# A change to a kernel

A Trainium2 kernel in raw Bass. Each change is traced through the code before it is run; then its result is given, and at the end why.

## The inputs

From the reference program:

~~~python
kernel_name = 'mk_hybrid_d1_jaxref_r8_7be352'
~~~

The reference program's inputs, by name, type and shape:

~~~text
L0_attn_a_x: float32 [2, 512, 256]
L0_attn_a_qkv: float32 [256, 768]
L0_attn_a_o_proj: float32 [256, 256]
L0_attn_a_gamma: float32 [256]
L0_attn_a_beta: float32 [256]
L0_attn_b_D_param: float32 [256]
L0_attn_b_log_dt: float32 [256]
L0_attn_b_A_real_log: float32 [256, 8]
L0_attn_b_A_imag: float32 [256, 8]
L0_attn_b_C_re: float32 [256, 8]
L0_attn_b_C_im: float32 [256, 8]
L0_ffn_gate_w: float32 [256, 768]
L0_ffn_up_w: float32 [256, 768]
L0_ffn_down_w: float32 [768, 256]
L0_ffn_gate_scale: float32 [768]
L0_ffn_up_scale: float32 [768]
L0_ffn_down_scale: float32 [256]
~~~

## The kernel

This version passes the check below. Parts that the changes do not touch are left out, as marked.

~~~python
from contextlib import ExitStack
import numpy as np
import concourse.bass as bass
from concourse import mybir
F32 = mybir.dt.float32
F16 = mybir.dt.float16
BF16 = mybir.dt.bfloat16
U32 = mybir.dt.uint32
I32 = mybir.dt.int32
ALU = mybir.AluOpType
ACT = mybir.ActivationFunctionType
AX_X = mybir.AxisListType.X
P = 128
EPS = 1e-5
MASKED = -3.0e38
WARM_UP = 14
ROUND = 1.5 * 2.0**23
FP8_LARGEST = 464.0
LOG2E = float(np.float32(np.log2(np.e)))
LN2_HI = 0.693145751953125
LN2_LO = float(np.log(2.0) - LN2_HI)
TWO_PI = [6.28125, 0.0019340515136718750, float(2 * np.pi - 6.28125 - 0.0019340515136718750)]
PI_BELOW = float(np.nextafter(np.float32(np.pi), np.float32(0)))
def hybrid_layer(nc, x, qkv, o_proj, gamma, beta, d_param, log_dt, a_real_log, a_imag, c_re, c_im,
                 gate_w, up_w, down_w, gate_scale, up_scale, down_scale, out):
    B, S, H = x.shape
    KEY = qkv.shape[1] // 3
    I = gate_w.shape[1]
    N = a_imag.shape[1]
    T = S // P
    C = H // P
    M = I // P
    K = B * T
    HN = C * N
    assert KEY == H and C == 2 and T == 4 and B == 2 and H * 2 == 512
    ctx = ExitStack()
    with ctx:
        def sb(name, shape, dt=F32):
            return ctx.enter_context(nc.sbuf_tensor(name, shape, dt))
        def sem(name):
            return ctx.enter_context(nc.semaphore(name))
# ... lines 42 to 72 left out
        largest = sb("largest", [P, 4])
        beyond = sb("beyond", [P, 4])
        down_scale_all = sb("down_scale_all", [P, H])
        ident = sb("ident", [P, P])
# ... lines 77 to 85 left out
        scale_rows = sb("scale_rows", [2 * M, P])
        scales = sb("scales", [P, 2 * M])
        gate_scales, up_scales = scales[:, 0:M], scales[:, M:2 * M]
        stats = sb("stats", [P, 4, K, 6])
        mean_var = sb("mean_var", [P, 4, K, 2])
        var_eps = sb("var_eps", [P, 5, K])
        rstd = sb("rstd", [P, 5, K])
        one_rstd = sb("one_rstd", [P, K])
        mean_rstd = sb("mean_rstd", [P, 4, K])
        neg_mean_rstd = sb("neg_mean_rstd", [P, 4, K])
        bound = sb("bound", [P, 8, M])
        up_scales_fit = sb("up_scales_fit", [P, M])
        h_head = sb("h_head", [P, C, S], F16)
        h_tail = sb("h_tail", [P, C, S], F16)
        silu_table = sb("silu_table", [P, 1])
        gated = sb("gated", [P, 2, S])
        FUSED = 4
        fused = sb("fused", [P, FUSED, S])
        f_head = sb("f_head", [P, M, S], F16)
        f_tail = sb("f_tail", [P, M, S], F16)
        s4d_in = sb("s4d_in", [P, 4, HN])
        e_in = sb("e_in", [P, HN + C])
        s4d = sb("s4d", [P, 40, HN + C])
        two_k = sb("two_k", [P, HN + C], I32)
        taps = sb("taps", [P, 2, C])
        taps_all = sb("taps_all", [P, 2, H])
        x_lag = sb("x_lag", [P, T, H])
        x2_lag = sb("x2_lag", [P, T, H])
        psum = ctx.enter_context(nc.psum_tensor("psum", [P, 8, 512], F32))
        taps_dram = nc.dram_tensor("taps_dram", (2, H), F32)
        x_loaded = [sem(f"x_loaded{n}") for n in range(K // 2)]
        q_loaded, k_loaded, v_loaded, wo_loaded = sem("q_loaded"), sem("k_loaded"), sem("v_loaded"), sem("wo_loaded")
        params_loaded, scales_loaded = sem("params_loaded"), sem("scales_loaded")
        a_loaded, c_loaded = sem("a_loaded"), sem("c_loaded")
        w_loaded = [sem("gate_loaded"), sem("up_loaded"), sem("down_loaded")]
        down_scale_loaded = sem("down_scale_loaded")
        taps_stored, taps_loaded, out_stored = sem("taps_stored"), sem("taps_loaded"), sem("out_stored")
        pool_step = sem("pool_step")
        ident_ready, consts_ready = sem("ident_ready"), sem("consts_ready")
        params_turned, params_ready = sem("params_turned"), sem("params_ready")
        scales_turned, scales_ready = sem("scales_turned"), sem("scales_ready")
        dve_step = sem("dve_step")
        stats_ready = [sem(f"stats_ready{n}") for n in range(4)]
        rstd_ready = [sem(f"rstd_ready{n}") for n in range(4)]
        shift_ready = [None] + [sem(f"shift_ready{n}") for n in (1, 2, 3)]
        z2_ready = sem("z2_ready")
        z_ready, z_turned = sem("z_ready"), sem("z_turned")
        xn_by_act, xn_by_dve = sem("xn_by_act"), sem("xn_by_dve")
        w_turned_pe, w_turned_ready = sem("w_turned_pe"), sem("w_turned_ready")
        wqk_made, wvo_made, wqk_ready, wvo_ready = sem("wqk_made"), sem("wvo_made"), sem("wqk_ready"), sem("wvo_ready")
        g_made, g_by_act, g_by_dve = sem("g_made"), sem("g_by_act"), sem("g_by_dve")
        v_made, v_by_act, v_by_dve = sem("v_made"), sem("v_by_act"), sem("v_by_dve")
        x_plus_ready = sem("x_plus_ready")
        scores_made, max_ready, probs_ready = sem("scores_made"), sem("max_ready"), sem("probs_ready")
        probs_turned, probs_cols_ready = sem("probs_turned"), sem("probs_cols_ready")
        attn_made, x1_ready = sem("attn_made"), sem("x1_ready")
        squares_ready, norms_made, norms_read = sem("squares_ready"), sem("norms_made"), sem("norms_read")
        x_plus_scales_ready = sem("x_plus_scales_ready")
        beyond_ready, beyond_summed = sem("beyond_ready"), sem("beyond_summed")
        fit_ready, bound_squared, bound_ready = sem("fit_ready"), sem("bound_squared"), sem("bound_ready")
        grid_ready, gate_up_ready, down_ready = sem("grid_ready"), sem("gate_up_ready"), sem("down_ready")
        h_ready = [sem("h_first_ready"), sem("h_second_ready")]
        h_turned, h_head_ready, h_tail_ready = sem("h_turned"), sem("h_head_ready"), sem("h_tail_ready")
        gate_made, up_made, gated_ready = sem("gate_made"), sem("up_made"), sem("gated_ready")
        fused_ready, f_head_ready = sem("fused_ready"), sem("f_head_ready")
        f_tail_by_pool, f_tail_by_dve = sem("f_tail_by_pool"), sem("f_tail_by_dve")
        down_made, down_read = sem("down_made"), sem("down_read")
        x2_by_pool, x2_by_dve, x3_ready, lag_ready, x4_by_pool, x4_by_dve = sem("x2_by_pool"), sem("x2_by_dve"), sem("x3_ready"), sem("lag_ready"), sem("x4_by_pool"), sem("x4_by_dve")
        tanh_in, tanh_out, trig_in, trig_out, magnitude_ready, taps_ready = sem("tanh_in"), sem("tanh_out"), sem("trig_in"), sem("trig_out"), sem("magnitude_ready"), sem("taps_ready")
        POOL_TAILS = (1, 3, 4)
        DVE_TAILS = tuple(m for m in range(M) if m not in POOL_TAILS)
        BANK_WT, BANK_WQK, BANK_WVO, BANK_PARAMS, BANK_SCALES, BANK_NORMS = [4, 5, 3], 2, 3, 7, 4, 5
        BANK_Z = [[0, 1], [4, 5]]
        BANK_G = [[6, 7], [0, 1]]
        BANK_V = [[2, 3], [4, 5]]
        BANK_S, BANK_PT, BANK_O = [6, 7], [2, 3], [0, 1]
        raws = (gate_raw, up_raw, down_raw)
        def flat(tensor):
            return tensor[:].rearrange("p c n -> p (c n)")
        BANK_H, BANK_GATE, BANK_UP, BANK_DOWN = [4, 5], [6, 2], [7, 3], [0, 1]
        x_tiles = x.rearrange("b (t p) h -> p (b t) h", p=P)
        out_tiles = out.rearrange("b (t p) h -> p (b t) h", p=P)
        tile_of = [(b, t) for b in range(B) for t in range(T)]
        block = ctx.enter_context(nc.Block())
        @block.sync
        def _(sp):
            def load_x(n):
                sp.dma_start(x_in[:, 2 * n:2 * n + 2, :], x_tiles[:, 2 * n:2 * n + 2, :]).then_inc(x_loaded[n], 16)
            def load_chunks(to, array, loaded):
                sp.dma_start(to, array.rearrange("(c p) n -> p c n", p=P)).then_inc(loaded, 16)
            def load_rows(to, vectors, loaded):
                at = 0
                for vector in vectors:
                    n = vector.shape[0] // P
                    sp.dma_start(to[at:at + n, :], vector.rearrange("(m p) -> m p", p=P)).then_inc(loaded, 16)
                    at += n
            load_x(0)
            load_chunks(qkv_sb[:, :, 0:KEY], qkv[:, 0:KEY], q_loaded)
            load_x(1)
            load_chunks(qkv_sb[:, :, KEY:2 * KEY], qkv[:, KEY:2 * KEY], k_loaded)
            load_rows(param_rows, (gamma, beta, log_dt, d_param), params_loaded)
            load_chunks(qkv_sb[:, :, 2 * KEY:], qkv[:, 2 * KEY:], v_loaded)
            load_x(2)
            load_x(3)
            load_chunks(wo_sb[:], o_proj, wo_loaded)
            load_rows(scale_rows, (gate_scale, up_scale), scales_loaded)
            load_chunks(gate_raw[:], gate_w, w_loaded[0])
            load_chunks(up_raw[:], up_w, w_loaded[1])
            load_chunks(down_raw[:], down_w, w_loaded[2])
            sp.dma_start(down_scale_all[:], down_scale.partition_broadcast(P)).then_inc(down_scale_loaded, 16)
            sp.wait_ge(taps_ready, 1)
            with nc.allow_non_contiguous_dma(reason="256 taps, one per partition"):
                for k in range(2):
                    sp.dma_start(taps_dram.ap()[k].rearrange("(c p) -> p c", p=P), taps[:, k, :]).then_inc(taps_stored, 16)
            sp.wait_ge(taps_stored, 32)
            sp.dma_start(taps_all[:], taps_dram.ap().partition_broadcast(P)).then_inc(taps_loaded, 16)
            def store(tiles):
                sp.dma_start(out_tiles[:, tiles, :], x4[:, tiles, :]).then_inc(out_stored, 16)
# ... lines 204 to 212 left out
        def _(pool):
            count = [0]
            def step(ins):
                count[0] += 1
                ins.then_inc(pool_step, 1)
                pool.wait_ge(pool_step, count[0])
# ... lines 219 to 222 left out
            def load_s4d(n, array, loaded):
                pool.dma_start(s4d_in[:, n, :].rearrange("p (c n) -> p c n", c=C),
                               array.rearrange("(c p) n -> p c n", p=P)).then_inc(loaded, 16)
            load_s4d(0, a_real_log, a_loaded)
            load_s4d(1, a_imag, a_loaded)
            def inverse_std(n, k, count=1, twice=False, negative_mean=False):
                pool.wait_ge(stats_ready[n], k + count)
                factor, eps = (1.0 + EPS, EPS * EPS) if twice else (1.0, EPS)
# ... lines 231 to 240 left out
            def mark(ins):
                count[0] += 1
                ins.then_inc(pool_step, 1)
            def settle():
                pool.wait_ge(pool_step, count[0])
            at = lambda n: s4d[:, n, 0:HN]
            omega, cr, ci, decay = s4d_in[:, 1, :], s4d_in[:, 2, :], s4d_in[:, 3, :], at(7)
            def product(n, left, right, op=ALU.mult):
                mark(pool.tensor_tensor(at(n), left, right, op))
# ... lines 250 to 289 left out
            def taps_end():
                parts = [s4d[:, n, 0:HN].rearrange("p (c n) -> p c n", c=C) for n in (33, 37)]
                width = N
                while width > 1:
                    width //= 2
                    for part in parts:
                        mark(pool.tensor_tensor(part[:, :, 0:width], part[:, :, 0:width], part[:, :, width:2 * width], ALU.add))
                    settle()
                mark(pool.tensor_scalar(s4d[:, 38, 0:C], parts[0][:, :, 0], 2.0, 1.0, ALU.mult, ALU.mult))
                settle()
                pool.tensor_tensor(taps[:, 0, :], s4d[:, 38, 0:C], d_params, ALU.add)
                pool.tensor_scalar(taps[:, 1, :], parts[1][:, :, 0], 2.0, 1.0, ALU.mult, ALU.mult).then_inc(taps_ready, 1)
            for k in range(0, K, 2):
                inverse_std(0, k, 2, twice=True)
                if k == T - 2:
                    load_s4d(2, c_re, c_loaded)
# ... lines 306 to 334 left out
            for part in pieces:
                mark(pool.tensor_tensor(flat(down_q)[:, part], flat(down_raw)[:, part], grid[2][:, part], ALU.subtract))
            inverse_std(1, 0, 2, negative_mean=True)
            pool.wait_ge(bound_squared, 1)
            pool.tensor_tensor(bound[:, 4, :], bound[:, 3, :], pos_half[:], ALU.pow).then_inc(bound_ready, 1)
            taps_begin()
            inverse_std(1, 2, 2, negative_mean=True)
            pool.wait_ge(fit_ready, 1)
            for m in range(M):
                pool.tensor_scalar(down16[:, m, :], down_q[:, m, :], bound[:, 6, m:m + 1], 1.0, ALU.mult,
                                   ALU.mult).then_inc(down_ready, 1)
            inverse_std(1, T, 2, negative_mean=True)
            taps_middle()
            inverse_std(1, T + 2, 2, negative_mean=True)
            taps_end()
            def tail(n, m):
                pool.wait_ge(f_head_ready, M * n + m + 1)
                pool.tensor_tensor(f_tail[:, m, :], fused[:, m % FUSED, :], f_head[:, m, :],
                                   ALU.subtract).then_inc(f_tail_by_pool, 1)
            def residual(n, new, old, tiles, ready):
                for k in tiles:
                    pool.wait_ge(down_read, K * n + k + 1)
                    pool.tensor_tensor(new[:, k, :], scaled_down[:, k, :], old[:, k, :], ALU.add).then_inc(ready, 1)
            def lag_tap():
                pool.wait_ge(taps_loaded, 16)
                for t in range(T):
                    pool.wait_ge(z2_ready, t + 1)
                    mark(pool.tensor_tensor(x_lag[:, t, :], x_lag[:, t, :], taps_all[:, 1, :], ALU.mult))
            def add_lag(t):
                pool.tensor_tensor(x2_lag[:, t, :], x2[:, T + t, :], x_lag[:, t, :], ALU.add).then_inc(lag_ready, 1)
            for n in range(2 * B):
                first = T * (n - 1)
                if n in (1, 2):
# ... lines 368 to 376 left out
                    if n == 2:
                        add_lag(2)
                        add_lag(3)
                        tail(n, POOL_TAILS[0])
                    inverse_std(3, first, 2, negative_mean=True)
                    tail(n, POOL_TAILS[1])
                    inverse_std(3, first + 2, 2)
# ... lines 384 to 394 left out
        def _(act):
            def turned(w):
                act.wait_ge(w_turned_pe, w + 1)
                act.activation(w_turned[:, w, :, :].rearrange("p c n -> p (c n)"), psum[:, BANK_WT[w], :],
                               ACT.Copy).then_inc(w_turned_ready, 1)
            def xn_chunk(b):
                act.wait_ge(params_ready, 1)
                act.wait_ge(z_turned, C * b + 1)
                act.activation(xn_cols[:, b, 0, :], psum[:, BANK_Z[b][0], :], ACT.Identity, scale=gammas[:, 0:1],
                               bias=betas[:, 0:1]).then_inc(xn_by_act, 1)
            def g_part(b):
                act.wait_ge(g_made, C * b + 1)
                act.activation(g_cols[:, b, 0, :], psum[:, BANK_G[b][0], :], ACT.Copy,
                               scale=float(KEY) ** -0.5).then_inc(g_by_act, 1)
            def v_part(b):
                act.wait_ge(v_made, 2 * b + 1)
                act.activation(v_rows[:, b, 0:2, :].rearrange("p t n -> p (t n)"), psum[:, BANK_V[b][0], :],
                               ACT.Copy).then_inc(v_by_act, 1)
            turned(0)
            turned(1)
            xn_chunk(0)
            act.wait_ge(wqk_made, 1)
            act.activation(wqk[:].rearrange("p c n -> p (c n)"), psum[:, BANK_WQK, :], ACT.Copy).then_inc(wqk_ready, 1)
            act.wait_ge(tanh_in, 1)
            act.activation(s4d[:, 3, :], s4d[:, 2, :], ACT.Tanh, scale=0.5).then_inc(tanh_out, 1)
            turned(2)
            g_part(0)
            act.wait_ge(wvo_made, 1)
            act.activation(wvo[:].rearrange("p c n -> p (c n)"), psum[:, BANK_WVO, :], ACT.Copy).then_inc(wvo_ready, 1)
            xn_chunk(1)
            act.wait_ge(trig_in, 1)
# ... lines 426 to 429 left out
            act.wait_ge(scales_turned, 1)
            act.activation(scales[:], psum[:, BANK_SCALES, 0:2 * M], ACT.Copy).then_inc(scales_ready, 1)
            def square_weights(w):
                act.wait_ge(w_loaded[w], 16)
                act.activation(square[w][:], flat(raws[w]), ACT.Square).then_inc(squares_ready, 1)
            def add_norm(k):
                act.wait_ge(x_plus_scales_ready, 1)
                act.activation(x_plus[:, k, :], x_in[:, k, :], ACT.Identity, scale=one_rstd[:, k:k + 1],
                               bias=neg_mean_rstd[:, 0, k:k + 1]).then_inc(x_plus_ready, 1)
            def normalise(n, k, source):
                b, t = tile_of[k]
                act.wait_ge(shift_ready[n], k + 1 if n == 1 else 2 * b + t + 1)
                act.activation(h_rows[:, k % T, :], source[:, k, :], ACT.Identity, scale=rstd[:, n, k:k + 1],
                               bias=neg_mean_rstd[:, n, k:k + 1]).then_inc(h_ready[t // 2], 1)
            def exp_scores(k):
                W = P * (k % T + 1)
                act.wait_ge(max_ready, k + 1)
                if k >= 2:
                    act.wait_ge(probs_turned, k - 1)
                act.activation(probs[:, k % 2, 0:W], psum[:, BANK_S[k % 2], 0:W], ACT.Exp,
                               bias=neg_max[:, k:k + 1], accum_out=row_sum[:, k:k + 1]).then_inc(probs_ready, 1)
            def copy_probs(k):
                W = P * (k % T + 1)
                act.wait_ge(probs_turned, k + 1)
                if k >= 2:
                    act.wait_ge(attn_made, k - 1)
                act.activation(probs_cols[:, k % 2, 0:W], psum[:, BANK_PT[k % 2], 0:W],
                               ACT.Copy).then_inc(probs_cols_ready, 1)
            def copy_h(n):
                for c in range(C):
                    act.wait_ge(h_turned, C * n + c + 1)
                    act.activation(h_head[:, c, :], psum[:, BANK_H[c], :], ACT.Copy).then_inc(h_head_ready, 1)
            square_weights(0)
            exp_scores(0)
# ... lines 464 to 481 left out
            def gate(n, m):
                act.wait_ge(gate_made, M * n + m + 1)
                act.activation(gated[:, m % 2, :], psum[:, BANK_GATE[m % 2], :], ACT.Silu,
                               scale=gate_scales[:, m:m + 1]).then_inc(gated_ready, 1)
            for n in range(2 * B):
# ... lines 487 to 489 left out
                for m in range(M):
# ... lines 491 to 493 left out
                    act.activation(f_head[:, m, :], fused[:, m % FUSED, :], ACT.Copy).then_inc(f_head_ready, 1)
                    if n == 0 and m in (1, 2):
                        for k in range(T + 2 * (m - 1), T + 2 * m):
                            normalise(1, k, x1)
                    if n == 1 and m == 2:
                        for t in range(T):
                            act.wait_ge(shift_ready[2], t + 1)
                            act.activation(x_lag[:, t, :], x2[:, t, :], ACT.Identity, scale=rstd[:, 2, t:t + 1],
                                           bias=neg_mean_rstd[:, 2, t:t + 1]).then_inc(z2_ready, 1)
                    if n in (1, 2) and m == 3:
                        for k in range(T * (n - 1), T * (n - 1) + 2):
                            normalise(3, k, x3)
        @block.vector
        def _(dve):
            count = [0]
            def step(ins):
                count[0] += 1
                ins.then_inc(dve_step, 1)
                dve.wait_ge(dve_step, count[0])
            def mark(ins):
                count[0] += 1
                ins.then_inc(dve_step, 1)
            def settle():
                dve.wait_ge(dve_step, count[0])
            def tile_stats(n, tiles, source):
                for k in tiles:
                    mark(dve.bn_stats(stats[:, n, k, :], source[:, k, :]))
                settle()
                for k in tiles:
                    dve.bn_aggr(mean_var[:, n, k, :], stats[:, n, k, :]).then_inc(stats_ready[n], 1)
            def normalise(tiles):
                for k in tiles:
                    dve.wait_ge(rstd_ready[0], k + 1)
                    dve.tensor_scalar(normed[:, k, :], x_in[:, k, :], mean_var[:, 0, k, 0:1], rstd[:, 0, k:k + 1],
                                      ALU.subtract, ALU.mult).then_inc(z_ready, 1)
            def first_stats(b):
                for k in range(T * b, T * b + T, 2):
                    dve.wait_ge(x_loaded[k // 2], 16)
                    tile_stats(0, [k, k + 1], x_in)
            first_stats(0)
            normalise(range(T))
            dve.wait_ge(params_turned, 1)
            dve.tensor_copy(params[:], psum[:, BANK_PARAMS, 0:4 * C]).then_inc(params_ready, 1)
            def xn_chunk(b):
                dve.wait_ge(params_ready, 1)
                dve.wait_ge(z_turned, C * b + 2)
                dve.tensor_scalar(xn_cols[:, b, 1, :], psum[:, BANK_Z[b][1], :], gammas[:, 1:2], betas[:, 1:2],
                                  ALU.mult, ALU.add).then_inc(xn_by_dve, 1)
            def g_chunk(b):
                dve.wait_ge(g_made, C * b + 2)
                dve.tensor_scalar(g_cols[:, b, 1, :], psum[:, BANK_G[b][1], :], float(KEY) ** -0.5, None,
                                  ALU.mult).then_inc(g_by_dve, 1)
            def v_half(b):
                dve.wait_ge(v_made, 2 * b + 2)
                dve.tensor_copy(v_rows[:, b, 2:4, :].rearrange("p t n -> p (t n)"),
                                psum[:, BANK_V[b][1], :]).then_inc(v_by_dve, 1)
            W2 = HN + C
            st = lambda n, w=HN: s4d[:, n, 0:w]
            def exp_reduce():
                dve.wait_ge(a_loaded, 32)
                dve.wait_ge(params_ready, 1)
                dve.tensor_copy(e_in[:, 0:HN], s4d_in[:, 0, :])
                step(dve.tensor_copy(e_in[:, HN:W2], log_dts))
                step(dve.tensor_scalar(st(0, W2), e_in[:], LOG2E, ROUND, ALU.mult, ALU.add))
                step(dve.tensor_scalar(st(0, W2), st(0, W2), -ROUND, None, ALU.add))
                step(dve.scalar_tensor_tensor(out=st(1, W2), in0=st(0, W2), scalar=-LN2_HI, in1=e_in[:], op0=ALU.mult, op1=ALU.add))
                step(dve.scalar_tensor_tensor(out=st(2, W2), in0=st(0, W2), scalar=-LN2_LO, in1=st(1, W2), op0=ALU.mult, op1=ALU.add))
                step(dve.tensor_scalar(st(4, W2), st(0, W2), -127.0, 128.0, ALU.max, ALU.min))
                dve.tensor_scalar(two_k[:], st(4, W2), 127.0, 2.0**23, ALU.add, ALU.mult).then_inc(tanh_in, 1)
            def exp_finish():
                dve.wait_ge(tanh_in, 1)
                dve.wait_ge(tanh_out, 1)
                step(dve.tensor_scalar(st(4, W2), st(3, W2), -1.0, 1.0, ALU.mult, ALU.add))
                step(dve.reciprocal(st(5, W2), st(4, W2)))
                step(dve.scalar_tensor_tensor(out=st(6, W2), in0=st(3, W2), scalar=1.0, in1=st(5, W2), op0=ALU.add, op1=ALU.mult))
                step(dve.tensor_tensor(st(7, W2), st(6, W2), two_k[:].bitcast(F32), ALU.mult))
                for c in range(C):
                    dt = s4d[:, 7, HN + c:HN + c + 1]
                    cs = slice(N * c, N * c + N)
                    dve.tensor_scalar(s4d[:, 8, cs], s4d[:, 7, cs], dt, -1.0, ALU.mult, ALU.mult)
                    step(dve.tensor_scalar(s4d[:, 13, cs], s4d_in[:, 1, cs], dt, None, ALU.mult))
            def reduce_angle():
                step(dve.tensor_scalar(st(14), st(13), 1.0 / (2.0 * np.pi), ROUND, ALU.mult, ALU.add))
                step(dve.tensor_scalar(st(14), st(14), -ROUND, None, ALU.add))
                for part in TWO_PI:
                    step(dve.scalar_tensor_tensor(out=st(13), in0=st(14), scalar=-part, in1=st(13), op0=ALU.mult, op1=ALU.add))
                dve.tensor_scalar(st(9), st(13), -PI_BELOW, PI_BELOW, ALU.max, ALU.min).then_inc(trig_in, 1)
            def magnitude():
                w, a = s4d_in[:, 1, :], st(7)
                mark(dve.tensor_tensor(st(27), a, a, ALU.mult))
                mark(dve.tensor_tensor(st(28), w, w, ALU.mult))
                dve.wait_ge(trig_out, 1)
                step(dve.tensor_scalar(st(15), st(10), -1.0, 1.0, ALU.mult, ALU.add))
                mark(dve.reciprocal(st(16), st(15)))
                step(dve.tensor_tensor(st(28), st(27), st(28), ALU.add))
                dve.reciprocal(st(29), st(28))
                dve.scalar_tensor_tensor(out=st(17), in0=st(10), scalar=2.0, in1=st(16), op0=ALU.mult,
                                         op1=ALU.mult).then_inc(magnitude_ready, 1)
            def weight_grid(w):
                dve.wait_ge(w_loaded[w], 16)
                step(dve.tensor_scalar(grid[w][:].bitcast(U32), flat(raws[w]).bitcast(U32), 0x7F800000, None, ALU.bitwise_and))
                dve.tensor_scalar(grid[w][:], grid[w][:], 2.0**-6, 1.5 * 2.0**20, ALU.max, ALU.mult).then_inc(grid_ready, 1)
            def largest_weight(w):
                rounded = (gate16, up16, down_q)[w]
                mark(dve.tensor_reduce(largest[:, w:w + 1], flat(rounded), AX_X, ALU.max, apply_absolute_value=True))
            def mark_beyond():
                settle()
                step(dve.tensor_reduce(largest[:, 3:4], largest[:, 0:3], AX_X, ALU.max))
                dve.tensor_scalar(beyond[:, 0:1], largest[:, 3:4], FP8_LARGEST, None, ALU.is_gt).then_inc(beyond_ready, 1)
            def void_beyond():
                dve.wait_ge(beyond_summed, 1)
                step(dve.tensor_scalar(beyond[:, 1:2], psum[:, BANK_H[0], 0:1], 0.0, 3e38, ALU.is_gt, ALU.mult))
                step(dve.tensor_scalar(beyond[:, 2:3], beyond[:, 1:2], 3e38, None, ALU.mult))
                step(dve.tensor_tensor(beyond[:, 3:4], beyond[:, 2:3], beyond[:, 2:3], ALU.subtract))
                step(dve.tensor_scalar(down_scale_all[:], down_scale_all[:], beyond[:, 3:4], None, ALU.add))
            def read_norms():
                dve.wait_ge(norms_made, 1)
                mark(dve.tensor_scalar(bound[:, 0, :], psum[:, BANK_NORMS, 0:M], 2.26, 5e-4, ALU.mult, ALU.add))
                dve.tensor_scalar(bound[:, 1, :], psum[:, BANK_NORMS, M:2 * M], 2.26, 5e-4, ALU.mult,
                                  ALU.add).then_inc(norms_read, 1)
            def bound_gate_up():
                dve.wait_ge(norms_read, 1)
                dve.wait_ge(scales_ready, 1)
                mark(dve.tensor_tensor(bound[:, 2, :], gate_scales, up_scales, ALU.mult))
                settle()
                mark(dve.tensor_tensor(bound[:, 2, :], bound[:, 2, :], bound[:, 2, :], ALU.mult))
                mark(dve.tensor_tensor(bound[:, 1, :], bound[:, 1, :], bound[:, 0, :], ALU.mult))
                settle()
                dve.scalar_tensor_tensor(out=bound[:, 3, :], in0=bound[:, 1, :], scalar=65536.0, in1=bound[:, 2, :],
                                         op0=ALU.mult, op1=ALU.mult).then_inc(bound_squared, 1)
            def fit_powers():
                dve.wait_ge(bound_ready, 1)
                step(dve.tensor_scalar(bound[:, 5, :].bitcast(U32), bound[:, 4, :].bitcast(U32), 0x7F800000, None, ALU.bitwise_and))
                step(dve.tensor_scalar(bound[:, 6, :], bound[:, 5, :], 2.0**-80, 2.0**-14, ALU.max, ALU.mult))
                step(dve.reciprocal(bound[:, 7, :], bound[:, 6, :]))
                dve.tensor_tensor(up_scales_fit[:], up_scales, bound[:, 7, :], ALU.mult).then_inc(fit_ready, 1)
            def h_tails(n):
                for c in range(C):
                    dve.wait_ge(h_head_ready, C * n + c + 1)
                    dve.tensor_tensor(h_tail[:, c, :], psum[:, BANK_H[c], :], h_head[:, c, :],
                                      ALU.subtract).then_inc(h_tail_ready, 1)
            def row_max(k):
                dve.wait_ge(scores_made, k + 1)
                dve.tensor_reduce(neg_max[:, k:k + 1], psum[:, BANK_S[k % 2], 0:P * (k % T + 1)], AX_X, ALU.max,
                                  negate=True).then_inc(max_ready, 1)
            def attention_out(k):
                dve.wait_ge(probs_ready, k + 1)
                step(dve.reciprocal(inv_sum[:, k:k + 1], row_sum[:, k:k + 1]))
                dve.wait_ge(attn_made, k + 1)
                dve.wait_ge(x_plus_ready, k + 1)
                dve.scalar_tensor_tensor(out=x1[:, k, :], in0=psum[:, BANK_O[k % 2], 0:H], scalar=inv_sum[:, k:k + 1],
                                         in1=x_plus[:, k, :], op0=ALU.mult, op1=ALU.add).then_inc(x1_ready, 1)
                dve.wait_ge(x1_ready, k + 1)
                tile_stats(1, [k], x1)
            xn_chunk(0)
            exp_reduce()
            first_stats(1)
            exp_finish()
            normalise(range(T, K))
            g_chunk(0)
            reduce_angle()
            weight_grid(0)
            xn_chunk(1)
            magnitude()
            weight_grid(1)
            v_half(0)
            row_max(0)
            g_chunk(1)
            weight_grid(2)
            row_max(1)
# ... lines 664 to 676 left out
            def ffn_scale(j):
                k, t = j % K, j % T
                dve.wait_ge(down_made, j // 2 + 1)
                dve.tensor_tensor(scaled_down[:, k, :], psum[:, BANK_DOWN[t // 2], H * (t % 2):H * (t % 2) + H],
                                  down_scale_all[:], ALU.mult).then_inc(down_read, 1)
            def x2_stats(tiles):
                b, t = tile_of[tiles[0]]
                dve.wait_ge(x2_by_pool, 3 * b + (1 if t == 0 else 3))
                dve.wait_ge(x2_by_dve, b + 1)
                tile_stats(2, tiles, x2)
            def x3_stats(tiles):
                dve.wait_ge(x3_ready, tiles[-1] + 1)
                tile_stats(3, tiles, x3)
            def add_x1(k):
                dve.wait_ge(down_read, k + 1)
                dve.tensor_tensor(x2[:, k, :], scaled_down[:, k, :], x1[:, k, :], ALU.add).then_inc(x2_by_dve, 1)
            def s4d_begin(tiles):
                dve.wait_ge(taps_loaded, 16)
                for k in tiles:
                    mark(dve.scalar_tensor_tensor(out=normed[:, k, :], in0=x2[:, k, :], scalar=mean_var[:, 2, k, 0:1],
                                                  in1=taps_all[:, 0, :], op0=ALU.subtract, op1=ALU.mult))
            def s4d_end(tiles):
                settle()
                for k in tiles:
                    b, t = tile_of[k]
                    dve.wait_ge(rstd_ready[2], k + 1)
                    if b:
                        dve.wait_ge(lag_ready, t + 1)
                    dve.scalar_tensor_tensor(out=x3[:, k, :], in0=normed[:, k, :], scalar=rstd[:, 2, k:k + 1],
                                             in1=x2_lag[:, t, :] if b else x2[:, k, :], op0=ALU.mult,
                                             op1=ALU.add).then_inc(x3_ready, 1)
            def norm_rows(k):
                dve.wait_ge(rstd_ready[3], k + 1)
                dve.tensor_scalar(h_rows[:, k % T, :], x3[:, k, :], mean_var[:, 3, k, 0:1], rstd[:, 3, k:k + 1],
                                  ALU.subtract, ALU.mult).then_inc(h_ready[1], 1)
            def fuse(n, m):
                i = M * n + m
                dve.wait_ge(gated_ready, i + 1)
                dve.wait_ge(up_made, i + 1)
                if i >= FUSED and (m - FUSED) % M in POOL_TAILS:
                    dve.wait_ge(f_tail_by_pool, len(POOL_TAILS) * ((i - FUSED) // M) + POOL_TAILS.index((m - FUSED) % M) + 1)
                dve.scalar_tensor_tensor(out=fused[:, m % FUSED, :], in0=psum[:, BANK_UP[m % 2], :],
                                         scalar=up_scales_fit[:, m:m + 1], in1=gated[:, m % 2, :],
                                         op0=ALU.mult, op1=ALU.mult).then_inc(fused_ready, 1)
            def tail(n, m):
                dve.wait_ge(f_head_ready, M * n + m + 1)
                dve.tensor_tensor(f_tail[:, m, :], fused[:, m % FUSED, :], f_head[:, m, :],
                                  ALU.subtract).then_inc(f_tail_by_dve, 1)
            for n in range(2 * B):
                if n >= 1:
                    h_tails(n)
                    for j in range(T * (n - 1), T * n):
                        ffn_scale(j)
                if n in (1, 2):
                    tiles = list(range(T * (n - 1), T * n))
                    first, second = tiles[:2], tiles[2:]
                    add_x1(tiles[1])
                    x2_stats(first)
                    fuse(n, 0)
                    x2_stats(second)
                    fuse(n, 1)
                    tail(n, 0)
                    s4d_begin(first)
                    s4d_end(first)
                    fuse(n, 2)
                    x3_stats(first)
                    s4d_begin(second)
                    fuse(n, 3)
                    s4d_end(second)
                    tail(n, 2)
                    x3_stats(second)
                    fuse(n, 4)
                    fuse(n, 5)
                    for k in second:
                        norm_rows(k)
                    tail(n, 5)
                else:
                    for m in range(M):
                        fuse(n, m)
                        if m in DVE_TAILS:
                            tail(n, m)
                        if n == 0 and m == 3:
                            dve.wait_ge(gate_up_ready, 2)
                            largest_weight(0)
                        if n == 0 and m == 4:
                            largest_weight(1)
                        if n == 3 and m == 3:
                            void_beyond()
                    if n == 0:
                        dve.wait_ge(down_ready, M)
                        largest_weight(2)
                        mark_beyond()
            def add_x3(t):
                k = T + t
                dve.wait_ge(down_read, K + k + 1)
                dve.tensor_tensor(x4[:, k, :], scaled_down[:, k, :], x3[:, k, :], ALU.add).then_inc(x4_by_dve, 1)
            for t in (1, 3):
                ffn_scale(3 * T + t - 1)
                ffn_scale(3 * T + t)
                add_x3(t)
        @block.tensor
        def _(pe):
            def column(bank, start, width):
                return psum[:, bank, start:start + width]
            pe.wait_ge(ident_ready, 1)
            for n in range(WARM_UP):
                pe.transpose(column(BANK_NORMS, 0, P), ident[:], ident[:])
            def turn_w(w, loaded):
                pe.wait_ge(loaded, 16)
                for kc in range(C):
                    for c in range(C):
                        last = pe.transpose(column(BANK_WT[w], kc * H + c * P, P),
                                            qkv_sb[:, c, w * KEY + kc * P:w * KEY + kc * P + P], ident[:])
                last.then_inc(w_turned_pe, 1)
            def fold(bank, left, right):
                for c in range(C):
                    for kc in range(C):
                        last = pe.matmul(column(bank, c * H, H), w_turned[:, left, kc, c * P:c * P + P], right(kc),
                                         start=(kc == 0), stop=(kc == C - 1))
                return last
            def turn_z(b):
                for t in range(T):
                    pe.wait_ge(z_ready, T * b + t + 1)
                    for c in range(C):
                        turned = pe.transpose(column(BANK_Z[b][c], t * P, P), normed[:, T * b + t, c * P:c * P + P], ident[:])
                        if t == T - 1:
                            turned.then_inc(z_turned, 1)
            def make_g(b):
                pe.wait_ge(xn_by_act, b + 1)
                pe.wait_ge(xn_by_dve, b + 1)
                for j in range(C):
                    for c in range(C):
                        last = pe.matmul(column(BANK_G[b][j], 0, S), wqk[:, c, j * P:j * P + P], xn_cols[:, b, c, :],
                                         start=(c == 0), stop=(c == C - 1))
                    last.then_inc(g_made, 1)
            def make_v(b):
                for t in range(T):
                    for c in range(C):
                        last = pe.matmul(column(BANK_V[b][t // 2], H * (t % 2), H), xn_cols[:, b, c, t * P:t * P + P],
                                         wvo[:, c, :], start=(c == 0), stop=(c == C - 1))
                    if t % 2:
                        last.then_inc(v_made, 1)
            turn_w(0, q_loaded)
            turn_w(1, k_loaded)
            pe.wait_ge(params_loaded, 64)
            pe.transpose(column(BANK_PARAMS, 0, 4 * C), param_rows[:], ident[0:4 * C, 0:4 * C]).then_inc(params_turned, 1)
# ... lines 823 to 832 left out
            def scores(k):
# ... lines 834 to 843 left out
                W = P * (i + 1)
                for j in range(C):
                    pe.matmul(column(BANK_S[k % 2], 0, W), g_cols[:, b, j, i * P:i * P + P], xn_cols[:, b, j, 0:W],
                              start=(j == 0), stop=(j == C - 1))
                pe.matmul(column(BANK_S[k % 2], i * P, P), ident16[:], mask[:], start=False, stop=True,
                          skip_group_check=True).then_inc(scores_made, 1)
            def turn_probs(k):
                pe.wait_ge(probs_ready, k + 1)
                if k == 0:
                    pe.wait_ge(v_by_act, 1)
                    pe.wait_ge(v_by_dve, 1)
                if k >= 2:
                    pe.wait_ge(probs_cols_ready, k - 1)
                for t in range(k % T + 1):
                    last = pe.transpose(column(BANK_PT[k % 2], t * P, P), probs[:, k % 2, t * P:t * P + P], ident[:])
                last.then_inc(probs_turned, 1)
            def attend(k):
                b, i = tile_of[k]
                pe.wait_ge(probs_cols_ready, k + 1)
                if k == T:
                    pe.wait_ge(v_by_act, 2)
                    pe.wait_ge(v_by_dve, 2)
                if k >= 2:
                    pe.wait_ge(x1_ready, k - 1)
                for t in range(i + 1):
                    last = pe.matmul(column(BANK_O[k % 2], 0, H), probs_cols[:, k % 2, t * P:t * P + P],
                                     v_rows[:, b, t, :], start=(t == 0), stop=(t == i))
                last.then_inc(attn_made, 1)
            def channel_norms():
                pe.wait_ge(squares_ready, 2)
                pe.wait_ge(v_by_dve, 2)
                for w in range(2):
                    for m in range(M):
                        for c in range(C):
                            last = pe.matmul(column(BANK_NORMS, M * w + m, 1), square[w][:, c * I + m * P:c * I + m * P + P],
                                             ones16[:, 0:1], start=(c == 0), stop=(c == C - 1))
                last.then_inc(norms_made, 1)
            def turn_h(n, half, first=False):
                pe.wait_ge(h_ready[half], n * 2 + 2)
                if not first:
                    pe.wait_ge(h_tail_ready, n * C)
                for c in range(C):
                    for t in (2 * half, 2 * half + 1):
                        last = pe.transpose(column(BANK_H[c], t * P, P), h_rows[:, t, c * P:c * P + P], ident[:])
                    if half == 1:
                        last.then_inc(h_turned, 1)
            turn_z(1)
            pe.wait_ge(wvo_ready, 1)
            make_v(0)
            scores(0)
            pe.wait_ge(scales_loaded, 32)
            pe.wait_ge(xn_by_act, 2)
            pe.transpose(column(BANK_SCALES, 0, 2 * M), scale_rows[:], ident[0:2 * M, 0:2 * M]).then_inc(scales_turned, 1)
            make_g(1)
            scores(1)
            turn_probs(0)
            pe.wait_ge(scales_ready, 1)
            make_v(1)
            for k in range(2, K):
                scores(k)
                turn_probs(k - 1)
                if k == 4:
                    channel_norms()
                attend(k - 2)
            turn_probs(K - 1)
            attend(K - 2)
            pe.wait_ge(norms_read, 1)
            turn_h(0, 0, first=True)
            turn_h(0, 1, first=True)
            attend(K - 1)
            pe.wait_ge(gate_up_ready, 2)
            def gate_up(n, m):
                for w, banks, made, read in ((gate16, BANK_GATE, gate_made, gated_ready), (up16, BANK_UP, up_made, fused_ready)):
                    if m >= 2:
                        pe.wait_ge(read, n * M + (m - 1))
                    for part, ready in ((h_head, h_head_ready), (h_tail, h_tail_ready)):
                        for c in range(C):
                            if m == 0 and w is gate16:
                                pe.wait_ge(ready, n * C + (c + 1))
                            last = pe.matmul(column(banks[m % 2], 0, S), w[:, c, m * P:m * P + P], part[:, c, :],
                                             start=(part is h_head and c == 0), stop=(part is h_tail and c == C - 1))
                    last.then_inc(made, 1)
            def down(n, m):
                if m in POOL_TAILS:
                    pe.wait_ge(f_tail_by_pool, n * len(POOL_TAILS) + (POOL_TAILS.index(m) + 1))
                else:
                    pe.wait_ge(f_tail_by_dve, n * len(DVE_TAILS) + (DVE_TAILS.index(m) + 1))
                pe.wait_ge(down_ready, m + 1)
                for t in range(T):
                    for part in (f_head, f_tail):
                        last = pe.matmul(column(BANK_DOWN[t // 2], H * (t % 2), H), part[:, m, t * P:t * P + P],
                                         down16[:, m, :], start=(m == 0 and t % 2 == 0 and part is f_head),
                                         stop=(m == M - 1 and part is f_tail), skip_group_check=True)
                    if m == M - 1 and t % 2:
                        last.then_inc(down_made, 1)
            LAG = 3
            def ffn_pass(n, sum_beyond=False):
                for m in range(M):
                    gate_up(n, m)
                    if sum_beyond and m == 1:
                        pe.wait_ge(beyond_ready, 1)
                        pe.matmul(column(BANK_H[0], 0, 1), ones[:], beyond[:, 0:1], start=True,
                                  stop=True).then_inc(beyond_summed, 1)
                    if m >= LAG:
                        down(n, m - LAG)
            with pe.Fori(0, 2 * B - 1) as n:
                ffn_pass(n)
                turn_h(n + 1, 0)
                down(n, M - 3)
                turn_h(n + 1, 1)
                down(n, M - 2)
                down(n, M - 1)
            ffn_pass(2 * B - 1, sum_beyond=True)
            for m in range(M - LAG, M):
                down(2 * B - 1, m)
_INS = ['x', 'qkv', 'o_proj', 'gamma', 'beta', 'd_param', 'log_dt', 'a_real_log', 'a_imag', 'c_re', 'c_im',
        'gate_w', 'up_w', 'down_w', 'gate_scale', 'up_scale', 'down_scale']
def kernel(L0_attn_a_x, L0_attn_a_qkv, L0_attn_a_o_proj, L0_attn_a_gamma, L0_attn_a_beta, L0_attn_b_D_param,
           L0_attn_b_log_dt, L0_attn_b_A_real_log, L0_attn_b_A_imag, L0_attn_b_C_re, L0_attn_b_C_im, L0_ffn_gate_w,
           L0_ffn_up_w, L0_ffn_down_w, L0_ffn_gate_scale, L0_ffn_up_scale, L0_ffn_down_scale):
    import concourse.bacc as bacc
    from concourse.bass_utils import run_bass_kernel_spmd
    given = (L0_attn_a_x, L0_attn_a_qkv, L0_attn_a_o_proj, L0_attn_a_gamma, L0_attn_a_beta, L0_attn_b_D_param,
             L0_attn_b_log_dt, L0_attn_b_A_real_log, L0_attn_b_A_imag, L0_attn_b_C_re, L0_attn_b_C_im, L0_ffn_gate_w,
             L0_ffn_up_w, L0_ffn_down_w, L0_ffn_gate_scale, L0_ffn_up_scale, L0_ffn_down_scale)
    nc = bacc.Bacc("TRN2", target_bir_lowering=False, num_devices=1)
    arrays, aps = {}, []
    for name, value in zip(_INS, given):
        array = np.ascontiguousarray(value)
        arrays[f"in_{name}"] = array
        aps.append(nc.dram_tensor(f"in_{name}", array.shape, mybir.dt.from_np(array.dtype), kind="ExternalInput").ap())
    out = nc.dram_tensor("out", arrays["in_x"].shape, F32, kind="ExternalOutput").ap()
    hybrid_layer(nc, *aps, out)
    result = run_bass_kernel_spmd(nc, [arrays], core_ids=[0])
    return result.results[0]["out"]
~~~

## The check

Each version is built for the chip and then run in the instruction-level simulator with its race detector on. The run must end, and the outputs must be finite and agree with the reference within bounds. A version can fail by a data race, a semaphore race, a deadlock, NaN or inf, wrong values, a read of memory that it has not written, or a refusal by the build. The simulator fills memory that was never written with NaN and refuses most reads of bytes that still belong to an earlier tile.

## Change 1, to the kernel above

~~~diff
--- before.py
+++ after.py
@@ -744,6 +744,8 @@
                     fuse(n, 3)
                     s4d_end(second)
                     tail(n, 2)
+                    if n == 2:
+                        void_beyond()
                     x3_stats(second)
                     fuse(n, 4)
                     fuse(n, 5)
@@ -760,8 +762,6 @@
                             largest_weight(0)
                         if n == 0 and m == 4:
                             largest_weight(1)
-                        if n == 3 and m == 3:
-                            void_beyond()
                     if n == 0:
                         dve.wait_ge(down_ready, M)
                         largest_weight(2)
@@ -937,23 +937,24 @@
                     if m == M - 1 and t % 2:
                         last.then_inc(down_made, 1)
             LAG = 3
-            def ffn_pass(n, sum_beyond=False):
+            def ffn_pass(n):
                 for m in range(M):
                     gate_up(n, m)
-                    if sum_beyond and m == 1:
+                    if n == 2 and m == 1:
                         pe.wait_ge(beyond_ready, 1)
                         pe.matmul(column(BANK_H[0], 0, 1), ones[:], beyond[:, 0:1], start=True,
                                   stop=True).then_inc(beyond_summed, 1)
                     if m >= LAG:
                         down(n, m - LAG)
-            with pe.Fori(0, 2 * B - 1) as n:
+            for n in range(2 * B):
                 ffn_pass(n)
+                if n == 2 * B - 1:
+                    break
                 turn_h(n + 1, 0)
                 down(n, M - 3)
                 turn_h(n + 1, 1)
                 down(n, M - 2)
                 down(n, M - 1)
-            ffn_pass(2 * B - 1, sum_beyond=True)
             for m in range(M - LAG, M):
                 down(2 * B - 1, m)
 _INS = ['x', 'qkv', 'o_proj', 'gamma', 'beta', 'd_param', 'log_dt', 'a_real_log', 'a_imag', 'c_re', 'c_im',
~~~

### Trace

1. Hunks in order.
 - DVE, n == 2 branch: `void_beyond()` is added between `tail(n, 2)` and `x3_stats(second)`. It touches `beyond_summed`, PSUM bank 4 column 0, `beyond[:, 1:4]` and `down_scale_all`.
 - DVE, else branch: the n == 3, m == 3 call is removed.
 - PE, `ffn_pass`: the `ones` × `beyond` matmul into `BANK_H[0]` (bank 4) moves from the final pass to n == 2, m == 1. It keeps `beyond_ready` and `beyond_summed`.
 - PE: `pe.Fori(0, 3)` plus a separate fourth pass becomes a Python loop n = 0..3 that breaks after `ffn_pass(3)`.

2. Loop shape. B = 2. The printed fuses 0..5 and `POOL_TAILS = (1, 3, 4)` with DVE tails 0, 2, 5 give M = 6. The new loop issues pass 0, turn_h(1), downs 3, 4, 5, then the same for passes 1 and 2, then pass 3, break, and downs 3, 4, 5 of pass 3. The old sequence was identical. Every wait value, such as `n * C + (c + 1)`, is now a plain integer: h_head 1..2, 3..4, 5..6, 7..8. No count changes.

3. Does the moved matmul destroy live h data? In pass 2, `gate_up(2, 0)` waits `h_head_ready` for 5 and 6, then `h_tail_ready` for 5 and 6. The ACT copies and the DVE subtractions from banks 4 and 5 for pass 2 have therefore completed before m == 1. The later matmuls read `h_head` and `h_tail` in SBUF. Writing column 0 of bank 4 at that point is ordered after all its readers.

4. Can the new waits hang? `beyond_ready` is raised by `mark_beyond()` at the end of DVE pass 0, which depends on `down_ready` and `gate_up_ready` only. `beyond_summed` is raised after `gate_up(2, 1)`, which waits on nothing later than `h_tails(2)`. DVE reaches `void_beyond` after `fuse(2, 3)`, which already needed `up_made` 16, so the PE has passed the sum matmul by then. Neither wait can block the other.

5. `down_scale_all` is rewritten earlier. Its readers are `ffn_scale` calls, all on DVE. Those for j = 4..7 precede the rewrite in pass 2. Those for j = 8..15 follow it, and `step` waits for the write to complete. With no weight above the limit the sum is 0: `0.0 is_gt` gives 0, times 3e38 gives 0, 0 − 0 = 0, and the scale is unchanged. Values hold if the PSUM read returns the sum.

6. What happens next to bank 4? Before the change nothing wrote it after the sum matmul, since pass 3 has no following `turn_h`. Now `turn_h(3, 0)` follows `ffn_pass(2)`. Its first transpose is `pe.transpose(column(BANK_H[c], t * P, P), ...)` with c = 0, t = 0: bank 4, columns 0..127, which includes column 0. The DVE read is `psum[:, BANK_H[0], 0:1]` in the first step of `void_beyond`. Which wait puts that read first?

7. Waits on the PE before that transpose.
 - `gate_up(2, 5)` waits `gated_ready` and `fused_ready` for 2·6 + 4 = 16. `fused_ready` 16 is `fuse(2, 3)`, earlier than `void_beyond` on DVE.
 - `down(2, 2)`, inside the pass at m = 5, waits `f_tail_by_dve` for 2·3 + 2 = 8. That is `tail(2, 2)`, the DVE instruction immediately before `void_beyond`, not one of its own.
 - `turn_h(3, 0)` waits `h_tail_ready` for 3·2 = 6, raised by `h_tails(2)` at the start of DVE pass 2.
 - `turn_h(3, 0)` waits `h_ready[0]` for 8, which comes through ACT.

8. Does the `h_ready[0]` chain pass through `void_beyond`? ACT raises it in `normalise(3, k, x3)` for k = 4, 5 at n = 2, m = 3, waiting `shift_ready[3]` for 3 and 4. Pool's `inverse_std(3, first, 2, negative_mean=True)` with first = 4 waits `stats_ready[3]` for 6. The body of `inverse_std` is partly left out, but its printed wait is k + count = 6. That count is supplied by `x3_stats(first)`, which stands before `s4d_begin(second)` and so before the read. The ACT position m = 3 further needs `f_head[3]`, made from `fuse(2, 3)`, again before the read. `x3_stats(second)`, which does follow `void_beyond`, feeds `stats_ready[3]` 8 and Pool's second call, needed only for the second half of h. Pool's call for the first half and its tail of m = 3 precede that second call.

9. Could a later semaphore cover it? `turn_h(3, 1)` waits `h_ready[1]`, which on DVE comes from `norm_rows` after `void_beyond`. That orders the half-1 transposes (columns 256..511), but the half-0 transposes are already issued ahead of them, as is `down(2, 3)`. `beyond_summed` runs from PE to DVE only. The inner `step` increments go to `dve_step`, on which PE has no wait in the printed lines. The omitted ACT and Pool lines lie in the pass preambles and gate sequencing; nothing printed in `void_beyond` signals another engine at all.

10. So after `tail(2, 2)` completes, DVE's read of bank 4 column 0 and PE's path through `down(2, 2)` to `turn_h(3, 0)` are concurrent. The Trainium skill's PSUM page states that a TensorE write and a VectorE read of one bank and quadrant must be semaphore-guarded, and that overlap raises a collision. If the transpose lands first, the read takes an h value for the sum, and a positive one would poison the scale. In likely timing the read wins, since eight matmuls stand between, but nothing enforces it.

11. Other places: the write of `beyond[:, 1:4]` is disjoint from column 0, which the matmul reads; the first `void_beyond` step also waits for the sum. The sum matmul's `start=True` clears only bank 4 bits, and a transpose there does not depend on them. No space changes.

12. Weighing: the loop rewrite, the new waits and the scale update hold. The unordered pair of the DVE read of bank 4 column 0 and the PE transpose of `turn_h(3, 0)` exists on every schedule as a missing order, and the race detector is expected to report it before any wrong value shows. The forecast is a data race on PSUM.

Verdict before the run: it fails with a data race (chance of passing: 5 in 100).

### Result

The version failed with a data race.

~~~text
PsumBankConflict: PSUM bank conflict (core 0): PE WRITE(psum) and the earlier DVE READ(psum) both use PSUM bank 4, partitions 0-31, and nothing orders them: the earlier instruction is DVE instruction #208 and engine PE is only synchronized with DVE instructions through #207.
Prior Instruction I-1040 : DVE TensorScalarPtr wait:S[beyond_summed]>=1 out=[dt.float32@beyond_set+1:[[4, 128], [1, 1]]] in=[dt.float32@psum_set+2048:[[4096, 128], [1, 1]], 0, 300000000000000000000000000000000000000] op0=AluOpType.is_gt reverse0=False op1=AluOpType.mult reverse1=False apply_transpose=False is_tensor_scalar_addr=False is_scalar_tensor_tensor=False is_tensor_tensor_scan=False negate_second_output=False  update:S[dve_step]++1
Current Instruction I-1725 :  PE Matmult wait:S[h_tail_ready]>=6 out=[dt.float32@psum_set+2048:[[4096, 128], [1, 128]]] in=[dt.float32@ident_set:[[128, 128], [1, 128]], dt.float32@h_rows_set:[[1024, 128], [1, 128]]] start_tensor_calc=True stop_tensor_calc=True is_transpose=True tile_size=(128, 128) tile_position=(0, 0) 
~~~

## Trying a fix

Step 10 found this: DVE #208 (I-1040) is `void_beyond`'s bank 4 read, and PE's I-1725 opens `turn_h(3, 0)`, synchronized only through #207. The read needs an order before it; placing `void_beyond()` ahead of `tail(n, 2)` uses the wait for 8 in `down(2, 2)`.

~~~diff
--- before.py
+++ after.py
@@ -744,7 +744,7 @@
                     fuse(n, 3)
                     s4d_end(second)
-                    tail(n, 2)
                     if n == 2:
                         void_beyond()
+                    tail(n, 2)
                     x3_stats(second)
                     fuse(n, 4)
~~~

`step` completes the bank 4 read before DVE issues `tail(2, 2)`, whose increment brings `f_tail_by_dve` to 8. PE waits for that 8 before `turn_h(3, 0)`, so the transpose follows the read. No count changes. The new dependence cannot close a cycle, because the sum matmul precedes `gate_up(2, 3)`, which `fuse(2, 3)` already needed. A second fault hidden in the unrolled PE stream or in left-out lines is the remaining risk, and a small one. Chance of passing: 93 in 100.

The patched version passed the check.

The run confirms that the swap leaves no conflict that the check reports; it was not run on a chip. The patch cures the fault, since the bank 4 read is complete before `tail(2, 2)` can signal. It orders a little more than the fault needs: `tail(2, 2)`, and so `down(2, 2)`, now also follows the three later steps of `void_beyond()`, which neither needs. The earlier sum and the Python loop stay.

## Why change 1 failed

The deciding rule is the Trainium skill's, on its PSUM page: a TensorE write and a VectorE read of one bank and quadrant at once raise `PSUM_COLLISION`, which the hardware does not arbitrate. In the kernel before the change the read belonged to pass 3, after which no `turn_h` follows, so nothing wrote bank 4 after that read. The code has no order on a chip either, so a collision or a read of an h value is possible there. Whether the timing would meet it is not run.

The trace in hindsight. The forecast was right. Steps 6 to 8 decided it: they find the later transpose, stop PE's knowledge at `tail(2, 2)` and show the `h_ready[0]` chain passing before the read. Step 4 is false in "depends on `down_ready` and `gate_up_ready` only": `mark_beyond()` also stands behind `fuse(0, 5)` and `tail(0, 5)`, hence behind `gated_ready` 6, `up_made` 6 and `f_head_ready` 6. No cycle follows from that, and the patched version keeps this order. Step 9 is too narrow in placing the omitted ACT and Pool lines in "the pass preambles and gate sequencing": part of `inverse_std` and lines ahead of the pass loops are left out too. Step 8 leaned on the partly omitted `inverse_std` and on Pool order; the failing run settles that no such path covers the read.

To carry over. When a PSUM read moves to an earlier pass, find the next PE write to that bank and quadrant and check that some semaphore PE waits on before it is raised, directly or through a chain of waits, by that read or a later compute instruction or drain of the reading engine, not by the instruction just ahead of it.
